# A change to a kernel

A Trainium2 kernel in raw Bass. Each change is traced through the code before it is run; then its result is given, and at the end why.

## The inputs

From the reference program:

~~~python
kernel_name = 'mk_prb_d1_jaxref_r4_5f0852'
~~~

The reference program's inputs, by name, type and shape:

~~~text
L0_attn_x: float32 [4, 512, 1024]
L0_attn_Wq: float32 [1024, 1024]
L0_attn_bq: float32 [1024]
L0_attn_Wk: float32 [1024, 1024]
L0_attn_bk: float32 [1024]
L0_attn_Wv: float32 [1024, 1024]
L0_attn_bv: float32 [1024]
L0_attn_Wo: float32 [1024, 1024]
L0_attn_bo: float32 [1024]
L0_ffn_gate_q: int32 [3584, 1024]
L0_ffn_gate_s: float32 [3584, 8]
L0_ffn_up_q: int32 [3584, 1024]
L0_ffn_up_s: float32 [3584, 8]
L0_ffn_down_q: int32 [1024, 3584]
L0_ffn_down_s: float32 [1024, 28]
~~~

## The kernel

This version passes the check below. Parts that the changes do not touch are left out, as marked.

~~~python
from contextlib import ExitStack
import numpy as np
import concourse.bass as bass
from concourse import mybir
F32 = mybir.dt.float32
F16 = mybir.dt.float16
I32 = mybir.dt.int32
ALU = mybir.AluOpType
ACT = mybir.ActivationFunctionType
AX_X = mybir.AxisListType.X
P = 128
HI, LO = 0, 1
BANK = 512
def build(nc, x_in, Wq, bq, Wk, bk, Wv, bv, Wo, bo, gate_q, gate_s, up_q, up_s, down_q, down_s, out):
    B, S, H = x_in.shape
    T = B * S
    KT = H // P
    DH = 32
    NH = H // DH
    TG = P // DH
    GROUPS = P // TG
    INTER = gate_q.shape[0]
    NI = INTER // P
    TT = T // P
    HALF = T // 2
    CHUNK = T // 4
    CT = CHUNK // P
    EPS = 1e-5
    THRESH = 0.001
    INV_SQRT_D = float(np.float32(1.0 / np.sqrt(DH)))
    W_SCALE = 64.0
    W_UNSCALE = 1.0 / W_SCALE
# ... lines 33 to 35 left out
    ctx_dram = nc.dram_tensor("ctx_scratch", [TT, P, 2, KT, P], F16).ap()
    xt_dram = nc.dram_tensor("xt_scratch", [TT, P, 2, KT, P], F16).ap()
    with ExitStack() as whole:
        def sem(name):
            return whole.enter_context(nc.semaphore(name))
        def sb(stack, name, shape, dt):
            return stack.enter_context(nc.sbuf_tensor(name, shape, dt))
        ident32 = sb(whole, "ident32", [P, P], F32)
        ident16 = sb(whole, "ident16", [P, P], F16)
        bias_o = sb(whole, "bias_o", [P, KT], F32)
        psum = whole.enter_context(nc.psum_tensor("banks", [P, 8, BANK], F32))
# ... lines 47 to 58 left out
                turned = sb(s2, "turned", [P, 3, P * NH], F16)
                probs_t = sb(s2, "probs_t", [P, GROUPS * P], F16)
                stacks = sb(s2, "stacks", [P, 3, NH, 4 * DH], F16)
                s_c = sb(s2, "s_c", [P, GROUPS, DH], F32)
                p_c = sb(s2, "p_c", [P, GROUPS, DH], F32)
                p_stack = sb(s2, "p_stack", [P, GROUPS, 4, DH], F16)
                ctx_32 = sb(s2, "ctx_32", [P, KT, P], F32)
                ctx_parts = sb(s2, "ctx_parts", [P, 2, KT, P], F16)
        LOWER = 74 * 1024
# ... lines 68 to 97 left out
        w_turned = sem("w_turned")
# ... lines 99 to 108 left out
        xn_ready = sem("xn_ready")
        x_turned = sem("x_turned")
        x_hi = sem("x_hi")
        x_lo = sem("x_lo")
        xt_stored = sem("xt_stored")
        unit_done = sem("unit_done")
        unit_copied = sem("unit_copied")
        unit_hi = sem("unit_hi")
        unit_lo = sem("unit_lo")
        batch_done = sem("batch_done")
        batch_out = [sem("batch_out_act"), sem("batch_out_dve")]
        s_done = sem("s_done")
        s_out = sem("s_out")
        row_max = sem("row_max")
        shifted = sem("shifted")
        exp_done = sem("exp_done")
        mask_done = sem("mask_done")
        sum_done = sem("sum_done")
        recip_done = sem("recip_done")
        norm_done = sem("norm_done")
        p_hi = sem("p_hi")
        p_lo = sem("p_lo")
        pv_done = sem("pv_done")
# ... lines 132 to 159 left out
        tail_added = sem("tail_added")
        res_loaded = [sem(f"res_loaded{k}") for k in range(4)]
        y_stored = sem("y_stored")
        anchors = sem("anchors")
        def anchor(eng):
            eng.sem_inc(anchors, 1)
        block = whole.enter_context(nc.Block())
        GATE, UP, DOWN = 0, 1, 2
        Q, K, V = 0, 1, 2
        STEPS = [["T0"], ["T1"], ["T2"], ["T3"], ["T4"], ["T5"], ["T6", "T7"], ["S0"], ["S1"], ["S2"],
                 ["S3"], ["T8"], ["T9"], ["T10"], ["T11"], ["X"], [], [], [], ["T12"], ["T13", "V0"],
                 ["T14", "V1"], ["T15", "V2"], ["V3"]]
        QUARTERS = len(STEPS)
        STATS_AT, ROOT_AT, NORM_AT, SHIFT_AT, EXP_AT, MASK_AT, DIVIDE_AT, P_AT = 6, 8, 9, 10, 11, 12, 13, 15
        CONTEXT_AT = 2
        LAST_UNITS = (QUARTERS - 2) // 2
        def walk(eng, first, body):
            first()
            body(1)
            with eng.Fori(2, TT - 1) as i:
                body(i)
            body(TT - 1)
            body(TT)
        NEXT_NORM = 18
        def opening(weights, first_x, quarter, next_norm, next_x):
            for w in range(4):
                weights(w)
            first_x()
            for w in range(4, 3 * KT):
                weights(w)
                quarter(w - 4)
                if w == NEXT_NORM:
                    next_norm()
            next_x()
            for s in range(3 * KT - 4, 3 * KT):
                quarter(s)
        def steps_of(i, s):
            for name in STEPS[s]:
                kind, n = name[0], int(name[1:] or 0)
                if kind == "X":
                    if not isinstance(i, int) or i + 1 < TT:
                        yield kind, n
                else:
                    yield kind, n
        def wo_half(part, n2):
            n, k = n2 // 2, 4 * (n2 % 2)
            return wo_t[:, part, k:k + 4, n * P:(n + 1) * P]
        def wo_bank():
            return psum[:, 1, :].rearrange("p (k r) -> p k r", r=P)
        def output_bank(n):
            return n % 2 if n > KT else 0
        def projects(i):
            return not (isinstance(i, int) and i == TT)
        def wait_pos(eng, s, value):
            if not isinstance(value, int) or value > 0:
                eng.wait_ge(s, value)
        BATCH_BANK = 2
        def pair(n):
            return psum[:, 4 + 2 * n:6 + 2 * n, :].rearrange("p b c -> p (b c)")
        X_TURN = 4
        def turn_of(w):
            return w if w < X_TURN else w + 1
        def rows_landed(w):
            return 16 * (w // 4 + 1) + 48 * max(0, w // 4 + 1 - 2 * KT // 4)
        def weight_pair(w):
            n = (4, 6, 2)[turn_of(w) % 3]
            return psum[:, n:n + 2, :].rearrange("p b c -> p (b c)")
        def x_pair(i):
            return pair(1) if isinstance(i, int) and i < 2 else pair(0)
        def batch_bank(m):
            return psum[:, BATCH_BANK + m % 2, :].bitcast(F16)
        def s_pair(k):
            return k % 2
        def v_pair(k):
            return (k + 1) % 2
        def block_copies(j, k, rs, engine_copy, out_sem):
            src = pair(v_pair(k)).rearrange("p (g c) -> p g c", c=P)
            for r in rs:
                for h4 in range(TG):
                    s_ap = src[r * DH:(r + 1) * DH, :, r * DH:(r + 1) * DH]\
                        .rearrange("p g (a h) -> p h a g", h=TG)[:, h4, :, :]
                    d_ap = ctx_32[h4 * DH:(h4 + 1) * DH, :, :]\
                        .rearrange("p a (g r) -> p r a g", r=TG)[:, r, :, 8 * k:8 * k + 8]
                    last = engine_copy(d_ap, s_ap)
            last.then_inc(out_sem, 1)
        def unit_view(u):
            return unit32[:, u % 2, :].rearrange("p (h d) -> p h d", d=DH)
        def stack_view(u, part):
            mat, x0 = u // 2, (u % 2) * (NH // 2)
            places = ((0, 1) if part == HI else (2, 3)) if mat == 0 else ((0, 2) if part == HI else (1, 3))
            return [stacks[:, mat, x0:x0 + NH // 2, n * DH:(n + 1) * DH] for n in places]
        def batch_dest(eng, j, m):
            if m < 8:
                wait_pos(eng, s_done, j * 4)
            else:
                wait_pos(eng, pv_done, j * 4)
            if m >= 12:
                return probs_t[:, (m - 12) * 8 * P:(m - 11) * 8 * P]
            return turned[:, m // 4, :].rearrange("p (t x) -> p t x", x=NH)[:, :, 8 * (m % 4):8 * (m % 4) + 8]
        def batch_source(m):
            return batch_bank(m) if m >= 12 else batch_bank(m).rearrange("p (x t) -> p t x", t=P)
        FIRST_DOWN = 20
        EARLY = 16 - FIRST_DOWN // 2
        def downs(t, idx):
            if idx % 2:
                return
            if idx >= FIRST_DOWN and has_prev(t):
                yield 1, (idx - FIRST_DOWN) // 2
            if idx < FIRST_DOWN and not (isinstance(t, int) and t < 2):
                yield 2, EARLY + idx // 2
        def downs_before(t, idx):
            if idx > FIRST_DOWN:
                return 16 * (t - 1) + (idx - FIRST_DOWN + 1) // 2
            if isinstance(t, int) and t < 2:
                return 0
            return 16 * (t - 2) + (EARLY + (idx + 1) // 2)
        def adds_to(idx):
            return idx - 2 * (1 + idx // 16)
        def has_prev(t):
            return not (isinstance(t, int) and t == 0)
        def has_next(t):
            return not (isinstance(t, int) and t == NI - 1)
        OUT = -1
        LEAD = 11
        TAIL = [(NI - 2, d) for d in range(EARLY, 16)] + [(NI - 1, d) for d in range(LEAD)]
# ... lines 285 to 287 left out
        def by_pool(item):
            return item[1] % 3 == (1 if item[0] == OUT else 0)
        TAIL_FROM = 16 * (NI - 2) + EARLY
        TAIL_POOL = [item for item in TAIL if by_pool(item)]
        TAIL_FAST = [item for item in TAIL if not by_pool(item)]
        def made_by(items, half):
            return 1 + max(n for n, (t, d) in enumerate(items) if t == NI - 1 and d // 8 == half)
        TURN_UP, TURN_DOWN, TURN_GATE = 5, 11, 25
        AFTER_TURN = {(TURN_UP + 1) // 2 + EARLY, (TURN_DOWN + 1) // 2 + EARLY, (TURN_GATE + 1 - FIRST_DOWN) // 2}
        def halves_of(d):
            return (1, 0) if d in AFTER_TURN else (0, 1)
        CONV_DOWN, CONV_GATE, CONV_UP = 7, 21, 27
        LAST_USE = (30, 31, 29)
        def gu_pair(n):
            return psum[:, 2 * n:2 * n + 2, :].rearrange("p b c -> p (b c)")
        def turned_weights(mat, t):
            if mat == DOWN:
                return down_t[:, :, :, :].rearrange("p a k o -> p (a k o)")[:, bass.ds((t % 2) * KT * P, KT * P)]
            return gu_t[:, mat, :, :].rearrange("p k o -> p (k o)")
        h_flat = h_parts.rearrange("p a b c d -> p (a b c d)")
        def h_part(t, half, part):
            return h_flat[:, bass.ds((t % 2) * (4 * HALF) + (half * 2 + part) * HALF, HALF)]
        def tiles(eng, body):
            body(0)
            body(1)
            with eng.Fori(2, NI - 1) as t:
                body(t)
            body(NI - 1)
        @block.tensor
        def _(pe):
            mm, turn = nc.tensor.matmul, nc.tensor.transpose
            pe.wait_ge(const_ready, 2)
            def weights(w):
# ... lines 321 to 328 left out
                for k in range(KT):
                    last = turn(weight_pair(w)[:, k * P:(k + 1) * P], w_rows[:, w % 4, k * P:(k + 1) * P],
                                ident32[:])
                last.then_inc(w_turned, 1)
            def turn_x(i):
                pe.wait_ge(xn_ready, i + 1)
# ... lines 335 to 352 left out
                for k in ks:
                    for n, (wp, xp) in enumerate(((HI, HI), (LO, HI), (HI, LO))):
                        at = (i % 2) * (2 * KT * P) + (xp * KT + k) * P
                        last = mm(psum[:, u % 2, :], xt_tile[:, :, :].rearrange("p a b -> p (a b)")[:, bass.ds(at, P)],
                                  wt[:, u // 2, wp, k, (u % 2) * BANK:(u % 2 + 1) * BANK],
                                  start=(k == 0 and n == 0), stop=(k == KT - 1 and n == 2))
                if s % 4 == 3:
                    last.then_inc(unit_done, 1)
            def batch(j, m):
                if m < 12 and m % 4 == 0:
                    pe.wait_ge(unit_lo, j * 6 + (2 * (m // 4) + 2))
                if m >= 12:
                    pe.wait_ge(p_lo, j * 4 + (m - 12 + 1))
                wait_pos(pe, batch_out[m % 2], j * 8 + m // 2)
                for n in range(8):
                    x = 8 * (m % 4) + n
                    src = stacks[:, m // 4, x, :] if m < 12 else p_stack[:, x, :, :].rearrange("p a b -> p (a b)")
                    last = turn(batch_bank(m)[:, n * P:(n + 1) * P], src, ident16[:])
                last.then_inc(batch_done, 1)
            def scores(j, k):
                if k == 0:
                    pe.wait_ge(batch_out[0], j * 8 + 4)
                    pe.wait_ge(batch_out[1], j * 8 + 4)
                    wait_pos(pe, pv_out[0], j * 4)
                    wait_pos(pe, pv_out[1], j * 4)
                elif k >= 2:
                    pe.wait_ge(s_out, j * 4 + (k - 1))
                for n in range(8):
                    at = (8 * k + n) * P
                    last = mm(pair(s_pair(k))[:, n * P:(n + 1) * P], turned[:, Q, at:at + P],
                              turned[:, K, at:at + P], start=True, stop=True)
                last.then_inc(s_done, 1)
            def head_products(j, k):
                if k == 0:
                    pe.wait_ge(batch_out[0], j * 8 + 6)
                    pe.wait_ge(batch_out[1], j * 8 + 6)
                    pe.wait_ge(s_out, j * 4 + 4)
                elif k == 1:
                    if not isinstance(j, int):
                        pe.wait_ge(x_lo, j + 3)
                        pe.wait_ge(x_hi, j + 3)
                    else:
                        pe.wait_ge(x_lo, min(j + 3, TT))
                        pe.wait_ge(x_hi, min(j + 3, TT))
                else:
                    pe.wait_ge(pv_out[0], j * 4 + (k - 1))
                    pe.wait_ge(pv_out[1], j * 4 + (k - 1))
                pe.wait_ge(batch_out[k % 2], j * 8 + (6 + k // 2 + 1))
                for n in range(8):
                    at = (8 * k + n) * P
                    last = mm(pair(v_pair(k))[:, n * P:(n + 1) * P], turned[:, V, at:at + P],
                              probs_t[:, at:at + P], start=True, stop=True)
                last.then_inc(pv_done, 1)
            def first_quarter(s):
                pe.wait_ge(w_hi, 4 * (s // 4) + 4)
                pe.wait_ge(w_lo, 4 * (s // 4) + 4)
                project(0, s)
            def turn_wo(n2):
                n, half = n2 // 2, n2 % 2
                pe.wait_ge(wo_loaded[n % 2], 16 * (n // 2 + 1))
                if n2 == 0:
                    pe.wait_ge(unit_copied, TT * 6)
                else:
                    pe.wait_ge(wo_hi, n2)
                    pe.wait_ge(wo_lo, n2)
                for k in range(4):
                    last = turn(psum[:, 1, k * P:(k + 1) * P],
                                wo_rows[:, n % 2, (4 * half + k) * P:(4 * half + k + 1) * P], ident32[:])
                last.then_inc(wo_turned, 1)
            def output_unit(n, ks):
# ... lines 423 to 436 left out
                if ks[-1] == KT - 1:
                    last.then_inc(proj_done, 1)
            def tile_2(i):
                for s in range(QUARTERS):
                    if projects(i):
                        project(i, s)
                    else:
                        if s < 2 * KT:
                            turn_wo(s)
                        if s >= 2:
                            output_unit(s // 2 - 1, range(4 * (s % 2), 4 * (s % 2) + 4))
                    for kind, n in steps_of(i, s):
                        if kind == "X":
                            turn_x(i + 1)
                        elif kind == "T":
                            batch(i - 1, n)
                        elif kind == "S":
                            scores(i - 1, n)
                        else:
                            head_products(i - 1, n)
            walk(pe, lambda: opening(weights, lambda: turn_x(0), first_quarter, lambda: None,
                             lambda: turn_x(1)), tile_2)
            def turn_q(mat, t, downs_made):
                pe.wait_ge(q_conv[mat], t + 1)
                wait_pos(pe, down_copied, 2 * downs_made - 1)
                bank = psum[:, 6, :].bitcast(F16)
                for k in range(KT):
                    last = turn(bank[:, k * P:(k + 1) * P], q_16[:, mat, k * P:(k + 1) * P], ident16[:])
                last.then_inc(q_turned[mat], 1)
            for n in range(LAST_UNITS, 4 * KT):
                if n == 4 * KT - 1:
                    pe.wait_ge(pv_out[0], TT * 4)
                    pe.wait_ge(pv_out[1], TT * 4)
                    turn_q(GATE, 0, 0)
                    pe.wait_ge(q_ready[GATE], 1)
# ... lines 472 to 489 left out
            def down_operands(t, d):
                if d == 0:
                    pe.wait_ge(q_ready[DOWN], t + 1)
                if d % 8 == 0:
                    pe.wait_ge(h_lo, t * 2 + (d // 8 + 1))
            def down_half(bank, t, d, c):
                half, ho = d // 8, d % 8
                weights = down_t[:, :, :, :].rearrange("p a k o -> p (a k o)")
                for part in (HI, LO):
                    at = (t % 2) * (4 * HALF) + ((half * 2 + part) * HALF + c * BANK)
                    last = mm(psum[:, bank, :], weights[:, bass.ds((t % 2) * (KT * P) + ho * P, P)],
                              h_flat[:, bass.ds(at, BANK)], start=(part == HI), stop=(part == LO))
                return last
            def down(t, d, n, order, order_before, turned=None):
                down_operands(t, d)
                for c in order:
                    wait_pos(pe, down_copied, 2 * n + (order_before.index(c) - 1))
                    if c == 0 and turned:
                        pe.wait_ge(q_ready[turned[0]], turned[1])
                    down_half(6 + c, t, d, c).then_inc(down_done, 1)
            pe.wait_ge(proj_out, 4 * KT)
# ... lines 511 to 531 left out
            def turn_out(u, pair_at, done, halves):
                for k in range(KT):
                    last = turn(psum[:, pair_at + k // 4, (k % 4) * P:(k % 4 + 1) * P],
                                acc[:, u // 8, k, (u % 8) * P:(u % 8 + 1) * P], ident32[:])
                    if k == KT - 1 or (halves and k == KT // 2 - 1):
                        last.then_inc(done, 1)
# ... lines 538 to 562 left out
        def _(act):
            run = nc.scalar.activation
            def weights(w):
                act.wait_ge(w_turned, w + 1)
                run(wt[:, w // KT, HI, :, (w % KT) * P:(w % KT + 1) * P],
                    weight_pair(w).rearrange("p (k r) -> p k r", r=P), ACT.Copy,
                    scale=W_SCALE).then_inc(w_hi, 1)
            def root(i):
                act.wait_ge(ln_var, i + 1)
                run(ln_small[:, 3:4], ln_small[:, 2:3], ACT.Sqrt).then_inc(ln_std, 1)
            def x_part(i):
                act.wait_ge(x_turned, i + 1)
                wait_pos(act, xt_stored, i * 16 - 16)
                wait_pos(act, unit_done, i * 6 - 6)
                flat = xt_tile[:, :, :].rearrange("p a b -> p (a b)")
                run(flat[:, bass.ds((i % 2) * (2 * KT * P), KT * P)], x_pair(i), ACT.Copy).then_inc(x_hi, 1)
            def unit_part(i, u):
                act.wait_ge(unit_copied, i * 6 + (u + 1))
                if not isinstance(i, int) or i:
                    act.wait_ge(batch_done, i * 16 + (4 * (u // 2) - 12))
                dst, src = stack_view(u, HI), unit_view(u)
                for n in range(2):
                    last = run(dst[n], src, ACT.Copy)
                last.then_inc(unit_hi, 1)
            def batch_copy(j, m):
                act.wait_ge(batch_done, j * 16 + (m + 1))
                dst = batch_dest(act, j, m)
                run(dst, batch_source(m), ACT.Copy).then_inc(batch_out[0], 1)
            def scores_out(j, k):
                act.wait_ge(s_done, j * 4 + (k + 1))
                if k == 0:
                    wait_pos(act, mask_done, j)
                src = pair(s_pair(k)).rearrange("p (g c) -> p g c", c=P)
                for r in range(TG):
                    last = run(s_c[r * DH:(r + 1) * DH, 8 * k:8 * k + 8, :],
                               src[r * DH:(r + 1) * DH, :, r * DH:(r + 1) * DH], ACT.Copy, scale=INV_SQRT_D)
                last.then_inc(s_out, 1)
            def exponentials(j):
                act.wait_ge(shifted, j + 1)
                run(p_c[:], p_c[:], ACT.Exp).then_inc(exp_done, 1)
            def prob_hi(j, q):
                if q == 0:
                    act.wait_ge(norm_done, j + 1)
                wait_pos(act, batch_done, j * 16 + (q - 3))
                for n in range(2):
                    last = run(p_stack[:, 8 * q:8 * q + 8, n, :], p_c[:, 8 * q:8 * q + 8, :], ACT.Copy)
                last.then_inc(p_hi, 1)
            def context_hi(j):
                act.wait_ge(pv_out[0], j * 4 + 4)
                act.wait_ge(pv_out[1], j * 4 + 4)
                wait_pos(act, ctx_stored, j * 16)
                run(ctx_parts[:, HI, :, :], ctx_32[:], ACT.Copy).then_inc(ctx_hi, 1)
            def head_copies(j, k):
                act.wait_ge(pv_done, j * 4 + (k + 1))
                if k == 0:
                    wait_pos(act, ctx_lo, j)
                block_copies(j, k, (0, 1), lambda d, s: run(d, s, ACT.Copy), pv_out[0])
            def wo_part(n2):
                act.wait_ge(wo_turned, n2 + 1)
                if n2 == 0:
                    act.wait_ge(unit_done, 6 * TT)
                run(wo_half(HI, n2), wo_bank(), ACT.Copy, scale=W_SCALE).then_inc(wo_hi, 1)
            def output_out(n):
                c, ho = n // KT, n % KT
                act.wait_ge(proj_done, n + 1)
                run(acc[:, c // 2, ho, (c % 2) * CHUNK:(c % 2 + 1) * CHUNK], psum[:, output_bank(n), :], ACT.Identity,
                    bias=bias_o[:, ho:ho + 1], scale=W_UNSCALE).then_inc(proj_out, 1)
            def tile_2(i):
                for s in range(QUARTERS):
                    if s == CONTEXT_AT and not (isinstance(i, int) and i == 1):
                        context_hi(i - 2)
                    if not projects(i):
                        if s < 2 * KT:
                            wo_part(s)
                        if s > 2 and s % 2:
                            output_out(s // 2 - 1)
                    for kind, n in steps_of(i, s):
                        if kind == "X":
                            x_part(i + 1)
                        elif kind == "T" and n % 2 == 0:
                            batch_copy(i - 1, n)
                        elif kind == "S":
                            scores_out(i - 1, n)
                        elif kind == "V":
                            head_copies(i - 1, n)
                    if s == ROOT_AT and (not isinstance(i, int) or i + 1 < TT):
                        root(i + 1)
                    if s == EXP_AT:
                        exponentials(i - 1)
                    if s == P_AT:
                        for q in range(4):
                            prob_hi(i - 1, q)
                    if s % 4 == 3 and projects(i):
                        unit_part(i, s // 4)
                if not projects(i):
                    context_hi(i - 1)
            root(0)
            def first_quarter(s):
                if s % 4 == 0 and s:
                    unit_part(0, s // 4 - 1)
                if s == QUARTERS - 1:
                    unit_part(0, 5)
            walk(act, lambda: opening(weights, lambda: x_part(0), first_quarter, lambda: root(1),
                              lambda: x_part(1)), tile_2)
            def conv(mat, t):
                act.wait_ge(q_loaded[mat], t * 16 + 16)
                wait_pos(act, q_turned[mat], t)
                run(q_16[:, mat, :], q_raw[:, mat, :], ACT.Copy).then_inc(q_conv[mat], 1)
            def keep(mat, t):
                act.wait_ge(q_turned[mat], t + 1)
                if mat == GATE:
                    wait_pos(act, gu_done, t * 32 - 16)
                if mat == UP:
                    wait_pos(act, gu_done, t * 32)
                if mat == DOWN:
                    wait_pos(act, down_done, t * 32 - 32)
                run(turned_weights(mat, t), psum[:, 6, :].bitcast(F16), ACT.Copy)\
                    .then_inc(q_ready[mat], 1)
            act.wait_ge(xt_stored, 16 * TT)
            act.wait_ge(ctx_lo, TT)
            for n in range(LAST_UNITS, 4 * KT):
                if n == 4 * KT - 4:
# ... lines 685 to 691 left out
            def first_group(t, mat, half):
                acc_of, scale = (g_acc, gate_scale) if mat == GATE else (u_acc, up_scale)
                act.wait_ge(gu_done, t * 32 + (16 * mat + half + 1))
                if mat == UP:
                    wait_pos(act, h_done, t * 2 + (half - 1))
                else:
                    wait_pos(act, silu_done, t * 2 + (half - 1))
                anchor(act)
                run(acc_of[:, half, :], gu_pair((16 * mat + half) % 3), ACT.Copy,
                    scale=scale[:, :, :].rearrange("p t k -> p (t k)")[:, bass.ds(t * KT, 1)]).then_inc(gu_first, 1)
            def silu(t, half):
                act.wait_ge(gu_added, t * 28 + (12 + half + 1))
                wait_pos(act, h_lo, t * 2 + (half - 1))
                wait_pos(act, h_hi, t * 2 + (half - 1))
                run(h_sb[:, half, :], g_acc[:, half, :], ACT.Silu).then_inc(silu_done, 1)
            def hidden_hi(t, half):
                act.wait_ge(h_done, t * 2 + (half + 1))
                run(h_part(t, half, HI), h_sb[:, half, :], ACT.Copy).then_inc(h_hi, 1)
            def down_copy(t, d, n, order):
                scale = 1.0
                if not (isinstance(t, int) and t == OUT):
                    scale = down_scale[:, :, :].rearrange("p h t -> p (h t)")[:, bass.ds(t + (d % 8) * NI, 1)]
                act.wait_ge(down_added, n + 1)
                buffer = (n if isinstance(n, int) else d) % 2
                for m, c in enumerate(order):
                    act.wait_ge(down_done, 2 * n + (m + 1))
                    anchor(act)
                    run(down_tmp[:, buffer, c * BANK:(c + 1) * BANK], psum[:, 6 + c, :], ACT.Copy, scale=scale)\
                        .then_inc(down_copied, 1)
# ... lines 721 to 750 left out
        def _(dve):
            v = nc.vector
            def layer_stats(i):
                dve.wait_ge(x_loaded, i * 16 + 16)
                for c in range(2):
                    v.bn_stats(stats[:, c, :], x_tile[:, c * 512:(c + 1) * 512]).then_inc(ln_stats, 1)
                dve.wait_ge(ln_stats, i * 2 + 2)
                anchor(dve)
                v.bn_aggr(ln_small[:, 0:2], stats[:, :, :]).then_inc(ln_mv, 1)
                dve.wait_ge(ln_mv, i + 1)
                v.tensor_scalar(ln_small[:, 2:3], ln_small[:, 1:2], EPS, None, ALU.add).then_inc(ln_var, 1)
            def layer_norm(i):
                dve.wait_ge(ln_std, i + 1)
                v.reciprocal(ln_small[:, 4:5], ln_small[:, 3:4]).then_inc(ln_rstd, 1)
                dve.wait_ge(ln_rstd, i + 1)
                v.tensor_scalar(x_tile[:], x_tile[:], ln_small[:, 0:1], ln_small[:, 4:5],
                                ALU.subtract, ALU.mult).then_inc(xn_ready, 1)
            def x_part(i):
                flat = xt_tile[:, :, :].rearrange("p a b -> p (a b)")
                dve.wait_ge(x_hi, i + 1)
                v.tensor_tensor(flat[:, bass.ds((i % 2) * (2 * KT * P) + KT * P, KT * P)], x_pair(i),
                                flat[:, bass.ds((i % 2) * (2 * KT * P), KT * P)], ALU.subtract).then_inc(x_lo, 1)
            def weights(w):
                at = slice((w % KT) * P, (w % KT + 1) * P)
                dve.wait_ge(w_hi, w + 1)
                v.scalar_tensor_tensor(out=wt[:, w // KT, LO, :, at],
                                       in0=weight_pair(w).rearrange("p (k r) -> p k r", r=P), scalar=W_SCALE,
                                       in1=wt[:, w // KT, HI, :, at], op0=ALU.mult,
                                       op1=ALU.subtract).then_inc(w_lo, 1)
            def unit_copy(i, u):
                dve.wait_ge(unit_done, i * 6 + (u + 1))
                wait_pos(dve, unit_lo, i * 6 + (u - 1))
                v.scalar_tensor_tensor(out=unit32[:, u % 2, :], in0=psum[:, u % 2, :], scalar=W_UNSCALE,
                                       in1=bias_qkv[:, u // 2, (u % 2) * BANK:(u % 2 + 1) * BANK],
                                       op0=ALU.mult, op1=ALU.add).then_inc(unit_copied, 1)
            def batch_copy(j, m):
                dve.wait_ge(batch_done, j * 16 + (m + 1))
                dst = batch_dest(dve, j, m)
                v.tensor_copy(dst, batch_source(m)).then_inc(batch_out[1], 1)
            def over_heads(ap):
                return ap.rearrange("p (g a) -> p g a", a=1).broadcast_to((P, GROUPS, DH))
            def softmax_shift(j):
                dve.wait_ge(s_out, j * 4 + 4)
                v.tensor_reduce(sums[:, 0, :], s_c[:], AX_X, ALU.max).then_inc(row_max, 1)
                dve.wait_ge(row_max, j + 1)
                wait_pos(dve, p_lo, j * 4)
                v.tensor_tensor(p_c[:], s_c[:], over_heads(sums[:, 0, :]), ALU.subtract).then_inc(shifted, 1)
            def softmax_mask(j):
                dve.wait_ge(exp_done, j + 1)
                v.scalar_tensor_tensor(out=p_c[:], in0=s_c[:], scalar=THRESH, in1=p_c[:],
                                       op0=ALU.is_gt, op1=ALU.mult).then_inc(mask_done, 1)
                dve.wait_ge(mask_done, j + 1)
                v.tensor_reduce(sums[:, 1, :], p_c[:], AX_X, ALU.add).then_inc(sum_done, 1)
            def softmax_divide(j):
                dve.wait_ge(sum_done, j + 1)
                v.reciprocal(sums[:, 2, :], sums[:, 1, :]).then_inc(recip_done, 1)
                dve.wait_ge(recip_done, j + 1)
                v.tensor_tensor(p_c[:], p_c[:], over_heads(sums[:, 2, :]), ALU.mult).then_inc(norm_done, 1)
            def head_copies(j, k):
                dve.wait_ge(pv_done, j * 4 + (k + 1))
                if k == 0:
                    wait_pos(dve, ctx_lo, j)
                block_copies(j, k, (2, 3), lambda d, s: v.tensor_copy(d, s), pv_out[1])
            def wo_part(n2):
                dve.wait_ge(wo_hi, n2 + 1)
                v.scalar_tensor_tensor(out=wo_half(LO, n2), in0=wo_bank(), scalar=W_SCALE, in1=wo_half(HI, n2),
                                       op0=ALU.mult, op1=ALU.subtract).then_inc(wo_lo, 1)
            def tile_2(i):
                more = not isinstance(i, int) or i + 1 < TT
                for s in range(QUARTERS):
                    if s % 4 == 3 and projects(i):
                        unit_copy(i, s // 4)
                    if not projects(i) and s < 2 * KT:
                        wo_part(s)
                    for kind, n in steps_of(i, s):
                        if kind == "X":
                            x_part(i + 1)
                        elif kind == "T" and n % 2:
                            batch_copy(i - 1, n)
                        elif kind == "V":
                            head_copies(i - 1, n)
                    if s == STATS_AT and more:
                        layer_stats(i + 1)
                    if s == NORM_AT and more:
                        layer_norm(i + 1)
                    if s == SHIFT_AT:
                        softmax_shift(i - 1)
                    if s == MASK_AT:
                        softmax_mask(i - 1)
                    if s == DIVIDE_AT:
                        softmax_divide(i - 1)
            layer_stats(0)
            layer_norm(0)
            def first_quarter(s):
                if s == 4:
                    dve.wait_ge(bias_loaded, 4 * 16)
                    dve.wait_ge(bias_turned, 1)
                if s % 4 == 0 and s:
                    unit_copy(0, s // 4 - 1)
                if s == QUARTERS - 1:
                    unit_copy(0, 5)
            def next_norm():
                layer_stats(1)
                layer_norm(1)
# ... lines 855 to 870 left out
            def hidden(t, half):
                dve.wait_ge(silu_done, t * 2 + (half + 1))
                dve.wait_ge(gu_added, t * 28 + (26 + half + 1))
                v.tensor_tensor(h_sb[:, half, :], h_sb[:, half, :], u_acc[:, half, :], ALU.mult).then_inc(h_done, 1)
            def hidden_lo(t, half):
                dve.wait_ge(h_hi, t * 2 + (half + 1))
                v.tensor_tensor(h_part(t, half, LO), h_sb[:, half, :], h_part(t, half, HI), ALU.subtract)\
                    .then_inc(h_lo, 1)
            def tile(t):
                if has_prev(t):
                    hidden(t - 1, 0)
                    hidden(t - 1, 1)
                for idx in range(32):
                    if idx // 2 % 8:
                        add_group(t, idx)
                    if idx in (16, 17) and has_prev(t):
                        hidden_lo(t - 1, idx - 16)
# ... lines 888 to 906 left out
        def _(pool):
            g = nc.gpsimd
            g.memset(ident32[:], 0.0).then_inc(const_mem, 1)
            g.memset(ident16[:], 0.0).then_inc(const_mem, 1)
            pool.wait_ge(const_mem, 2)
            for m in (ident32, ident16):
# ... lines 913 to 915 left out
            g.tensor_copy(bias_qkv[:, 2, :].rearrange("p (d h) -> p d h", h=NH),
                          unit32[:, :, :].rearrange("p a n -> p (a n)").rearrange("p (h d) -> p d h", d=DH))\
                .then_inc(bias_turned, 1)
            def lo_part(dst, src, hi):
                return g.tensor_tensor(dst, src, hi, ALU.subtract)
            def unit_part(i, u):
                pool.wait_ge(unit_hi, i * 6 + (u + 1))
                src, hi = unit_view(u), stack_view(u, HI)
                for n in range(2):
                    last = lo_part(stack_view(u, LO)[n], src, hi[n])
                last.then_inc(unit_lo, 1)
            def prob_lo(j, q):
                pool.wait_ge(p_hi, j * 4 + (q + 1))
                at = slice(8 * q, 8 * q + 8)
                for n in range(2):
                    last = lo_part(p_stack[:, at, 2 + n, :], p_c[:, at, :], p_stack[:, at, n, :])
                last.then_inc(p_lo, 1)
            def context_lo(j):
                pool.wait_ge(ctx_hi, j + 1)
                lo_part(ctx_parts[:, LO, :, :], ctx_32[:], ctx_parts[:, HI, :, :]).then_inc(ctx_lo, 1)
            def tile_2(i):
                for s in range(QUARTERS):
                    if s == P_AT:
                        for q in range(4):
                            prob_lo(i - 1, q)
                    if s % 4 == 3 and projects(i):
                        unit_part(i, s // 4)
                context_lo(i - 1)
            def first_units():
                for u in range(6):
                    unit_part(0, u)
            walk(pool, first_units, tile_2)
            pool.sem_inc(down_added, 2)
            def add_down(at, half, ho):
                pool.wait_ge(down_copied, at * 2 + 2)
                pool.wait_ge(down_added, at + 1)
                buffer = (at if isinstance(at, int) else 8 * half + ho) % 2
                g.tensor_tensor(acc[:, half, ho, :], acc[:, half, ho, :], down_tmp[:, buffer, :],
                                ALU.add).then_inc(down_added, 1)
# ... lines 955 to 959 left out
            for n, (t, d) in enumerate(TAIL_POOL):
                at = TAIL_FROM + n
                if t == OUT:
                    pool.wait_ge(down_copied, at * 2 + 2)
                    pool.wait_ge(res_loaded[d // 4], 16)
                    g.tensor_tensor(x_res[:, d, :], x_res[:, d, :], down_tmp[:, at % 2, :], ALU.add)\
# ... lines 966 to 969 left out
        def _(sp):
            sp.dma_start(x_tile[:], x_rows[0:P, :]).then_inc(x_loaded, 16)
            def load_w(w):
                if w >= 4:
                    sp.wait_ge(w_turned, w - 3)
                if w < 2 * KT:
                    sp.dma_start(w_rows[:, w % 4, :], (Wq, Wk)[w // KT][(w % KT) * P:(w % KT + 1) * P, :])\
                        .then_inc(w_loaded[w % 4], 16)
                else:
                    by_dim = Wv.rearrange("(h d) k -> d h k", d=DH)
                    for n in range(TG):
                        sp.dma_start(w_rows[n * NH:(n + 1) * NH, w % 4, :], by_dim[(w % KT) * TG + n, :, :])\
                            .then_inc(w_loaded[w % 4], 16)
            def load_x(i):
                sp.wait_ge(x_turned, i)
                sp.dma_start(x_tile[:], x_rows[bass.ds(i * P, P), :]).then_inc(x_loaded, 16)
            def store_xt(i):
                sp.wait_ge(x_lo, i + 1)
                anchor(sp)
                src = xt_tile[:, :, :].rearrange("p a b -> p (a b)")[:, bass.ds((i % 2) * (2 * KT * P), 2 * KT * P)]
                sp.dma_start(xt_dram.rearrange("t p a k c -> t p (a k c)")[bass.ds(i, 1), :, :]
                             .rearrange("t p c -> (t p) c"), src).then_inc(xt_stored, 16)
            for w in range(8):
                load_w(w)
# ... lines 994 to 996 left out
            sp.dma_start(bias_o[:], bo.rearrange("(g p) -> p g", p=P),
                         allow_slow_non_contiguous=True).then_inc(bias_loaded, 16)
            for w in range(8, 3 * KT):
                load_w(w)
                if w == 12:
                    store_xt(0)
                    load_x(1)
            def store_context(j):
                sp.wait_ge(ctx_lo, j + 1)
                anchor(sp)
                sp.dma_start(ctx_dram.rearrange("t p a k c -> t p (a k c)")[bass.ds(j, 1), :, :]
                             .rearrange("t p c -> (t p) c"),
                             ctx_parts[:, :, :, :].rearrange("p a k c -> p (a k c)")).then_inc(ctx_stored, 16)
            def load_context(c):
                sp.dma_start(ctx_t[c % 2].rearrange("p t a k c -> p t (a k c)"),
                             ctx_dram[c * CT:(c + 1) * CT].rearrange("t p a k c -> p t (a k c)"))\
                    .then_inc(ctx_loaded[c % 2], 16)
            def load_wo(n):
                if n >= 2:
                    sp.wait_ge(wo_turned, 2 * (n - 1))
                sp.dma_start(wo_rows[:, n % 2, :], Wo[n * P:(n + 1) * P, :]).then_inc(wo_loaded[n % 2], 16)
            def tile_2(i):
                if not isinstance(i, int) or i + 1 < TT:
                    load_x(i + 1)
                    store_xt(i + 1)
                if not projects(i):
                    for n in range(2, KT):
                        load_wo(n)
                    sp.wait_ge(unit_done, 6 * TT)
                    load_context(1)
                if isinstance(i, int) and i == TT - 1:
                    sp.wait_ge(unit_done, 6 * (TT - 1) + 2)
                    load_wo(0)
                    load_wo(1)
                    sp.wait_ge(ctx_stored, 16 * 2 * CT)
                    load_context(0)
                store_context(i - 1)
            walk(sp, lambda: store_xt(1), tile_2)
            sp.wait_ge(ctx_stored, 16 * TT)
            sp.wait_ge(xt_stored, 16 * TT)
            sp.wait_ge(pv_done, 4 * TT)
            for dst, s_in in ((gate_scale, gate_s), (up_scale, up_s)):
                sp.dma_start(dst[:], s_in.rearrange("(t p) g -> p t g", p=P)).then_inc(scales_loaded, 16)
            sp.dma_start(down_scale[:], down_s.rearrange("(h p) t -> p h t", p=P)).then_inc(scales_loaded, 16)
            for c in range(4):
                if c < 2:
                    sp.wait_ge(proj_done, KT * (c + 1))
# ... lines 1044 to 1048 left out
            def load_q(mat, t):
                wait_pos(sp, q_conv[mat], t)
                anchor(sp)
                if mat == DOWN:
                    sp.dma_start(q_raw[:, DOWN, :].rearrange("p (h i) -> p h i", i=P),
                                 down_q[:, bass.ds(t * P, P)].rearrange("(h p) i -> p h i", p=P))\
                        .then_inc(q_loaded[mat], 16)
                else:
                    src = gate_q if mat == GATE else up_q
                    sp.dma_start(q_raw[:, mat, :], src[bass.ds(t * P, P), :]).then_inc(q_loaded[mat], 16)
            for mat in (GATE, UP, DOWN):
                load_q(mat, 0)
# ... lines 1061 to 1068 left out
            for u in range(TT):
# ... lines 1070 to 1073 left out
                sp.dma_start(out_rows[u * P:(u + 1) * P, :], x_res[:, u, :]).then_inc(y_stored, 16)
            sp.wait_ge(y_stored, 16 * TT)
_INS = ["L0_attn_x", "L0_attn_Wq", "L0_attn_bq", "L0_attn_Wk", "L0_attn_bk", "L0_attn_Wv", "L0_attn_bv",
        "L0_attn_Wo", "L0_attn_bo", "L0_ffn_gate_q", "L0_ffn_gate_s", "L0_ffn_up_q", "L0_ffn_up_s",
        "L0_ffn_down_q", "L0_ffn_down_s"]
_OUTS = [((4, 512, 1024), "float32")]
def kernel(**inputs):
# ... lines 1081 to 1086 left out
    for name in _INS:
        a = _np.ascontiguousarray(inputs[name])
        arrays[f"in_{name}_dram"] = a
        args.append(nc.dram_tensor(f"in_{name}_dram", a.shape, _mybir.dt.from_np(a.dtype), kind="ExternalInput").ap())
    for i, (shape, dtype) in enumerate(_OUTS):
        dt = _mybir.dt.from_np(_np.dtype(dtype))
        args.append(nc.dram_tensor(f"out_{i}_dram", shape, dt, kind="ExternalOutput").ap())
# ... lines 1094 to 1098 left out
~~~

## The check

Each version is built for the chip and then run in the instruction-level simulator with its race detector on. The run must end, and the outputs must be finite and agree with the reference within bounds. A version can fail by a data race, a semaphore race, a deadlock, NaN or inf, wrong values, a read of memory that it has not written, or a refusal by the build. The simulator fills memory that was never written with NaN and refuses most reads of bytes that still belong to an earlier tile.

## Change 1, to the kernel above

~~~diff
--- before.py
+++ after.py
@@ -115,6 +115,8 @@
         unit_copied = sem("unit_copied")
         unit_hi = sem("unit_hi")
         unit_lo = sem("unit_lo")
+        k_turned = sem("k_turned")
+        p_turned = [sem(f"p_turned{k}") for k in range(4)]
         batch_done = sem("batch_done")
         batch_out = [sem("batch_out_act"), sem("batch_out_dve")]
         s_done = sem("s_done")
@@ -166,11 +168,10 @@
         block = whole.enter_context(nc.Block())
         GATE, UP, DOWN = 0, 1, 2
         Q, K, V = 0, 1, 2
-        STEPS = [["T0"], ["T1"], ["T2"], ["T3"], ["T4"], ["T5"], ["T6", "T7"], ["S0"], ["S1"], ["S2"],
-                 ["S3"], ["T8"], ["T9"], ["T10"], ["T11"], ["X"], [], [], [], ["T12"], ["T13", "V0"],
-                 ["T14", "V1"], ["T15", "V2"], ["V3"]]
+        STEPS = [["T0"], ["T1"], ["T2"], ["T3"], [], ["S0"], ["S1"], ["S2"], ["S3"], ["T4"], ["T5"], ["T6"],
+                 ["T7"], [], ["X"], [], [], [], [], ["V0"], ["V1"], ["V2"], ["V3"], []]
         QUARTERS = len(STEPS)
-        STATS_AT, ROOT_AT, NORM_AT, SHIFT_AT, EXP_AT, MASK_AT, DIVIDE_AT, P_AT = 6, 8, 9, 10, 11, 12, 13, 15
+        STATS_AT, ROOT_AT, NORM_AT, SHIFT_AT, EXP_AT, MASK_AT, DIVIDE_AT, P_AT = 4, 6, 7, 8, 9, 10, 11, 13
         CONTEXT_AT = 2
         LAST_UNITS = (QUARTERS - 2) // 2
         def walk(eng, first, body):
@@ -248,16 +249,18 @@
             mat, x0 = u // 2, (u % 2) * (NH // 2)
             places = ((0, 1) if part == HI else (2, 3)) if mat == 0 else ((0, 2) if part == HI else (1, 3))
             return [stacks[:, mat, x0:x0 + NH // 2, n * DH:(n + 1) * DH] for n in places]
+        k_turns = turned[:, K, :].rearrange("p (x t) -> p x t", t=P)
+        def batch_matrix(m):
+            return Q if m < 4 else V
         def batch_dest(eng, j, m):
-            if m < 8:
+            if batch_matrix(m) == Q:
                 wait_pos(eng, s_done, j * 4)
             else:
                 wait_pos(eng, pv_done, j * 4)
-            if m >= 12:
-                return probs_t[:, (m - 12) * 8 * P:(m - 11) * 8 * P]
-            return turned[:, m // 4, :].rearrange("p (t x) -> p t x", x=NH)[:, :, 8 * (m % 4):8 * (m % 4) + 8]
+            return turned[:, batch_matrix(m), :].rearrange("p (t x) -> p t x", x=NH)\
+                [:, :, 8 * (m % 4):8 * (m % 4) + 8]
         def batch_source(m):
-            return batch_bank(m) if m >= 12 else batch_bank(m).rearrange("p (x t) -> p t x", t=P)
+            return batch_bank(m).rearrange("p (x t) -> p t x", t=P)
         FIRST_DOWN = 20
         EARLY = 16 - FIRST_DOWN // 2
         def downs(t, idx):
@@ -359,20 +362,18 @@
                 if s % 4 == 3:
                     last.then_inc(unit_done, 1)
             def batch(j, m):
-                if m < 12 and m % 4 == 0:
-                    pe.wait_ge(unit_lo, j * 6 + (2 * (m // 4) + 2))
-                if m >= 12:
-                    pe.wait_ge(p_lo, j * 4 + (m - 12 + 1))
-                wait_pos(pe, batch_out[m % 2], j * 8 + m // 2)
+                mat = batch_matrix(m)
+                if m % 4 == 0:
+                    pe.wait_ge(unit_lo, j * 6 + (2 * mat + 2))
+                wait_pos(pe, batch_out[m % 2], j * 4 + m // 2)
                 for n in range(8):
-                    x = 8 * (m % 4) + n
-                    src = stacks[:, m // 4, x, :] if m < 12 else p_stack[:, x, :, :].rearrange("p a b -> p (a b)")
-                    last = turn(batch_bank(m)[:, n * P:(n + 1) * P], src, ident16[:])
+                    last = turn(batch_bank(m)[:, n * P:(n + 1) * P], stacks[:, mat, 8 * (m % 4) + n, :], ident16[:])
                 last.then_inc(batch_done, 1)
             def scores(j, k):
                 if k == 0:
-                    pe.wait_ge(batch_out[0], j * 8 + 4)
-                    pe.wait_ge(batch_out[1], j * 8 + 4)
+                    pe.wait_ge(batch_out[0], j * 4 + 2)
+                    pe.wait_ge(batch_out[1], j * 4 + 2)
+                    pe.wait_ge(k_turned, j * 16 + 16)
                     wait_pos(pe, pv_out[0], j * 4)
                     wait_pos(pe, pv_out[1], j * 4)
                 elif k >= 2:
@@ -380,12 +381,12 @@
                 for n in range(8):
                     at = (8 * k + n) * P
                     last = mm(pair(s_pair(k))[:, n * P:(n + 1) * P], turned[:, Q, at:at + P],
-                              turned[:, K, at:at + P], start=True, stop=True)
+                              k_turns[:, :, TG * (8 * k + n):TG * (8 * k + n + 1)], start=True, stop=True)
                 last.then_inc(s_done, 1)
             def head_products(j, k):
                 if k == 0:
-                    pe.wait_ge(batch_out[0], j * 8 + 6)
-                    pe.wait_ge(batch_out[1], j * 8 + 6)
+                    pe.wait_ge(batch_out[0], j * 4 + 4)
+                    pe.wait_ge(batch_out[1], j * 4 + 4)
                     pe.wait_ge(s_out, j * 4 + 4)
                 elif k == 1:
                     if not isinstance(j, int):
@@ -397,7 +398,7 @@
                 else:
                     pe.wait_ge(pv_out[0], j * 4 + (k - 1))
                     pe.wait_ge(pv_out[1], j * 4 + (k - 1))
-                pe.wait_ge(batch_out[k % 2], j * 8 + (6 + k // 2 + 1))
+                pe.wait_ge(p_turned[k], j * 16 + 16)
                 for n in range(8):
                     at = (8 * k + n) * P
                     last = mm(pair(v_pair(k))[:, n * P:(n + 1) * P], turned[:, V, at:at + P],
@@ -578,24 +579,26 @@
                 run(flat[:, bass.ds((i % 2) * (2 * KT * P), KT * P)], x_pair(i), ACT.Copy).then_inc(x_hi, 1)
             def unit_part(i, u):
                 act.wait_ge(unit_copied, i * 6 + (u + 1))
-                if not isinstance(i, int) or i:
-                    act.wait_ge(batch_done, i * 16 + (4 * (u // 2) - 12))
+                if u // 2 == K:
+                    wait_pos(act, k_turned, i * 16)
+                elif not isinstance(i, int) or i:
+                    act.wait_ge(batch_done, i * 8 + (2 * (u // 2) - 4))
                 dst, src = stack_view(u, HI), unit_view(u)
                 for n in range(2):
                     last = run(dst[n], src, ACT.Copy)
                 last.then_inc(unit_hi, 1)
             def batch_copy(j, m):
-                act.wait_ge(batch_done, j * 16 + (m + 1))
+                act.wait_ge(batch_done, j * 8 + (m + 1))
                 dst = batch_dest(act, j, m)
                 run(dst, batch_source(m), ACT.Copy).then_inc(batch_out[0], 1)
             def scores_out(j, k):
                 act.wait_ge(s_done, j * 4 + (k + 1))
                 if k == 0:
                     wait_pos(act, mask_done, j)
-                src = pair(s_pair(k)).rearrange("p (g c) -> p g c", c=P)
+                src = pair(s_pair(k)).rearrange("p (g h r) -> p g r h", r=TG, h=NH)
                 for r in range(TG):
                     last = run(s_c[r * DH:(r + 1) * DH, 8 * k:8 * k + 8, :],
-                               src[r * DH:(r + 1) * DH, :, r * DH:(r + 1) * DH], ACT.Copy, scale=INV_SQRT_D)
+                               src[r * DH:(r + 1) * DH, :, r, :], ACT.Copy, scale=INV_SQRT_D)
                 last.then_inc(s_out, 1)
             def exponentials(j):
                 act.wait_ge(shifted, j + 1)
@@ -603,7 +606,7 @@
             def prob_hi(j, q):
                 if q == 0:
                     act.wait_ge(norm_done, j + 1)
-                wait_pos(act, batch_done, j * 16 + (q - 3))
+                wait_pos(act, p_turned[q], j * 16)
                 for n in range(2):
                     last = run(p_stack[:, 8 * q:8 * q + 8, n, :], p_c[:, 8 * q:8 * q + 8, :], ACT.Copy)
                 last.then_inc(p_hi, 1)
@@ -784,7 +787,7 @@
                                        in1=bias_qkv[:, u // 2, (u % 2) * BANK:(u % 2 + 1) * BANK],
                                        op0=ALU.mult, op1=ALU.add).then_inc(unit_copied, 1)
             def batch_copy(j, m):
-                dve.wait_ge(batch_done, j * 16 + (m + 1))
+                dve.wait_ge(batch_done, j * 8 + (m + 1))
                 dst = batch_dest(dve, j, m)
                 v.tensor_copy(dst, batch_source(m)).then_inc(batch_out[1], 1)
             def over_heads(ap):
@@ -1007,6 +1010,25 @@
                 sp.dma_start(ctx_dram.rearrange("t p a k c -> t p (a k c)")[bass.ds(j, 1), :, :]
                              .rearrange("t p c -> (t p) c"),
                              ctx_parts[:, :, :, :].rearrange("p a k c -> p (a k c)")).then_inc(ctx_stored, 16)
+            def turn_k(i):
+                if isinstance(i, int) and i == 0:
+                    sp.wait_ge(w_turned, 3 * KT)
+                sp.wait_ge(unit_lo, i * 6 + (2 * K + 2))
+                anchor(sp)
+                wait_pos(sp, s_done, i * 4)
+                anchor(sp)
+                sp.dma_start_transpose(k_turns, stacks[:, K, :, :].rearrange("p x c -> p (x c)"))\
+                    .then_inc(k_turned, 16)
+            def turn_probs(j, q):
+                sp.wait_ge(p_lo, j * 4 + (q + 1))
+                if q == 0:
+                    anchor(sp)
+                    wait_pos(sp, pv_done, j * 4)
+                anchor(sp)
+                at = slice(8 * q, 8 * q + 8)
+                sp.dma_start_transpose(probs_t[:, :].rearrange("p (g c) -> p g c", c=P)[:, at, :],
+                                       p_stack[:, at, :, :].rearrange("p g n h -> p (g n h)"))\
+                    .then_inc(p_turned[q], 16)
             def load_context(c):
                 sp.dma_start(ctx_t[c % 2].rearrange("p t a k c -> p t (a k c)"),
                              ctx_dram[c * CT:(c + 1) * CT].rearrange("t p a k c -> p t (a k c)"))\
@@ -1018,7 +1040,14 @@
             def tile_2(i):
                 if not isinstance(i, int) or i + 1 < TT:
                     load_x(i + 1)
+                if not isinstance(i, int) or i > 1:
+                    store_context(i - 2)
+                if not isinstance(i, int) or i + 1 < TT:
                     store_xt(i + 1)
+                for q in range(4):
+                    turn_probs(i - 1, q)
+                if projects(i):
+                    turn_k(i)
                 if not projects(i):
                     for n in range(2, KT):
                         load_wo(n)
@@ -1030,8 +1059,11 @@
                     load_wo(1)
                     sp.wait_ge(ctx_stored, 16 * 2 * CT)
                     load_context(0)
-                store_context(i - 1)
-            walk(sp, lambda: store_xt(1), tile_2)
+            def first_tile():
+                turn_k(0)
+                store_xt(1)
+            walk(sp, first_tile, tile_2)
+            store_context(TT - 1)
             sp.wait_ge(ctx_stored, 16 * TT)
             sp.wait_ge(xt_stored, 16 * TT)
             sp.wait_ge(pv_done, 4 * TT)
~~~

### Trace

1. Hunks in diff order.
 - New semaphores `k_turned` and `p_turned[0..3]`.
 - `STEPS` is reordered to T0-T3 at s=0-3, S0-S3 at 5-8, T4-T7 at 9-12, X at 14 and V0-V3 at 19-22. It still has 24 entries. The `*_AT` constants other than `CONTEXT_AT` move earlier, with `P_AT` at 13.
 - `k_turns` is a view of `turned[:, K]`. `batch_matrix`, `batch_dest` and `batch_source` now cover only Q and V, so there are 8 batches per tile.
 - PE: `batch`, `scores` and `head_products` get new counts, and scores read `k_turns` strided.
 - ACT: `unit_part`, `batch_copy` and `prob_hi` get new waits, and `scores_out` a new source view.
 - DVE: `batch_copy` counts by 8.
 - SP: new `turn_k` and `turn_probs`, `store_context` moved and delayed by a tile, and a new `first_tile`.

2. Sizes: T = 4*512 = 2048, TT = 16, KT = 8, NH = 32, TG = 4, GROUPS = 32. `QUARTERS` = 24 and `LAST_UNITS` = 11, both unchanged. `walk` runs `first`, tile 1, tiles 2 to 14 in the loop, tile 15, then tile 16, where `projects` is false.

3. Are the DMA transposes legal? The operands are F16, on 128 partitions, SBUF to SBUF, and issued from SP. The Trainium skill's DMA page asks for HWDGE, an SBUF destination, 2-byte elements and partitions in multiples of 16. All hold. That page also warns of two transposing streams in flight together; every transpose here is issued from SP, so there is one stream.

4. Values of K. The transpose gives `k_turns[c, x, t]` = stack x, column c, row t. Group g takes t in 4g..4g+3 for all x, so its columns run (h, r). `scores_out` reads `"p (g h r) -> p g r h"` and picks r for output partitions r*32..r*32+31. Q columns are (t, x), so those partitions are token r. The diagonal blocks match. For probabilities, `"p g n h -> p (g n h)"` puts (n h) on partitions per g, as the removed PE transposes of `p_stack[:, x, :, :]` did.

5. Batch counts. `batch(j, m)` waits `batch_out[m % 2] >= j*4 + m//2`: at j=0, m=2 this is 1, from m=0; at j=1, m=0 it is 4, all even copies of tile 0. `unit_part` for Q waits `i*8 - 4`, the four Q batches of tile i-1, and for V `i*8`, all eight. For K it waits `k_turned >= i*16`, which is `turn_k(i-1)` landed. Overwriting of `stacks` is covered in all three cases.

6. Reads of the new destinations. `scores(j,0)` waits `k_turned >= j*16+16`. `head_products(j,k)` waits `p_turned[k] >= j*16+16`, and `p_turned[k]` has just one DMA per tile. Can two DMAs share `k_turned` in flight? `turn_k(i)` waits `s_done >= i*4`, which comes from scores that waited for the previous transpose in full, so no. The next `turn_probs` waits `pv_done >= j*4` at q=0 and the later q follow on SP. `p_stack` reuse by ACT waits `p_turned[q] >= j*16`. These are all ordered.

7. PSUM. Batches stay on banks 2 and 3. Scores use pairs 0 and 1 and wait for `pv_out >= j*4`; V0 on pair 1 waits `s_out >= j*4+4`; V1 on pair 0 waits `x_lo`. X at s=14 still follows S3 and precedes V1. The waits inside `turn_x` are left out, so nothing is concluded from them.

8. Start of SP. `first_tile` issues `turn_k(0)`: `w_turned >= 24`, then `unit_lo >= 4`. PE reaches both in `opening` without needing `store_xt(1)`: `x_part(1)` needs no `xt_stored` above 0, and `load_x(1)` went out at w=12. This start runs through.

9. Middle tile, i=5. SP: `load_x(6)`, `store_context(3)` waiting `ctx_lo >= 4`, `store_xt(6)` waiting `x_lo >= 7`, `turn_probs(4, q)`, then `turn_k(5)` waiting `unit_lo >= 34`. `context_hi(3)` is issued by ACT at s=2 of tile 5 and needs `ctx_stored >= 48`, stored in SP's tile 4. X comes at s=14, probabilities at s=13, K units by s=15, and their users V0 at s=19 and scores of the next tile. No cycle here.

10. Tile 15 on SP: `store_context(13)`, `turn_probs(14, q)`, `turn_k(15)`, then `load_wo(0)`, `load_wo(1)`, and `load_context(0)` after `ctx_stored >= 128`. Fourteen contexts have been issued by then, so this passes. `wo_loaded[0]` and `wo_loaded[1]` each reach 16.

11. Tile 16 on SP. The order is now `store_context(14)`, then `for q in range(4): turn_probs(i - 1, q)`, and only afterwards `for n in range(2, KT): load_wo(n)`. Does PE need `load_wo(2)` before the probabilities exist? `turn_probs(15, 0)` waits `p_lo >= 61`. Fifteen earlier tiles supply 60, so the 61st comes from `prob_lo(15, 0)`. That one waits `p_hi >= 61`, whose `prob_hi(15, 0)` waits `norm_done >= 16`; back through divide, mask, exp and shift, `softmax_shift(15)` waits `s_out >= 64`, and so all four `scores(15, k)`.

12. PE in tile 16 calls `turn_wo(s)` at the head of every quarter below 16. Quarters 0 to 3 use n=0 and n=1, both loaded. At s=4, `turn_wo(4)` has n=2 and waits `wo_loaded[0] >= 16*(2//2+1)` = 32. The second 16 comes only from `load_wo(2)`. S0 sits at s=5, behind this wait in PE program order.

13. The cycle: PE at s=4 waits for `load_wo(2)`; SP stands at `turn_probs(15, 0)` before `load_wo(2)`; that waits for `p_lo` 61; that needs scores(15), which PE issues from s=5. Could another line supply the count? In the printed code `wo_loaded` is raised only in `load_wo`. The SP lines left out after the walk come later in SP's program and cannot help. In the version before, `load_wo(2..7)` stood before `store_context(15)` and SP had no wait on tile 16's probabilities.

14. Other places: the second `context_hi(15)` in tile 16 needs `ctx_stored >= 240`, supplied by `store_context(14)`, issued before the blocked point. The final `store_context(15)` would be fine if reached.

15. Weighing: legality, layouts, counts and buffer reuse close on printed waits. The cycle in tile 16 occurs on every schedule, since both queues issue waits in program order and the counts are exact. No earlier race or refusal was found. The forecast is a deadlock in the last tile, with PE on `wo_loaded[0] >= 32` and SP on `p_lo >= 61`.

Verdict before the run: it deadlocks (chance of passing: 3 in 100).

### Result

The version deadlocked.

~~~text
DeadlockException: Deadlock detected!
simulate(): machine quiescent with 23 timeline(s) still parked — deadlock:
  core 0 I-1713: parked on SemWait { wait: SyncWait { sync_type: semaphore, id: 153, ant_name: Some("wo_loaded0"), wait_mode: sem_ge_imm, wait_value: Some(32), wait_reg: None }, receive_overhead_ns: 12 }
  core 0 I-4879: parked on SemWait { wait: SyncWait { sync_type: semaphore, id: 155, ant_name: Some("wo_turned"), wait_mode: sem_ge_imm, wait_value: Some(5), wait_reg: None }, receive_overhead_ns: 8 }
  core 0 I-6338: parked on SemWait { wait: SyncWait { sync_type: semaphore, id: 156, ant_name: Some("wo_hi"), wait_mode: sem_ge_imm, wait_value: Some(5), wait_reg: None }, receive_overhead_ns: 7 }
[cut]
~~~

## Trying a fix

Steps 11 to 13 found this cycle: `wo_loaded0` parked at 32 is `turn_wo(4)` lacking `load_wo(2)`, and the waits for 5 on `wo_turned` and `wo_hi` are its followers. SP must issue the Wo loads before `turn_probs(15, q)`. The printed message is cut.

~~~diff
--- before.py
+++ after.py
@@ -1045,8 +1045,4 @@
                 if not isinstance(i, int) or i + 1 < TT:
                     store_xt(i + 1)
-                for q in range(4):
-                    turn_probs(i - 1, q)
-                if projects(i):
-                    turn_k(i)
                 if not projects(i):
                     for n in range(2, KT):
@@ -1054,4 +1050,8 @@
                     sp.wait_ge(unit_done, 6 * TT)
                     load_context(1)
+                for q in range(4):
+                    turn_probs(i - 1, q)
+                if projects(i):
+                    turn_k(i)
                 if isinstance(i, int) and i == TT - 1:
                     sp.wait_ge(unit_done, 6 * (TT - 1) + 2)
~~~

In tile 16, `load_wo(7)` needs `wo_turned` at 12, reached at s=11, before any use of tile 15's probabilities; V0 comes at s=19, so `turn_probs(15, q)` can follow. `store_context(14)` needs only ACT's s=2, served by `load_wo(0)` and `load_wo(1)`. No count, buffer or earlier tile changes. The remaining risk is a race or wrong value in the last tile or behind it, or a left-out wait in `turn_x` or `output_unit`. Chance of passing: 85 in 100.

The patched version passed the check.

The pass confirms that the Wo loads ahead of `turn_probs(15, q)` end the cycle; the patched version was not run on a chip. The patch cures the fault and keeps the DMA transposes. It also puts `load_wo(7)`, `load_context(1)` and the `unit_done` wait of 96 before the transposes, more order than the cycle needs. On ACT `prob_hi(15, q)` follows `wo_part(13)`, and `turn_wo(13)` uses n=6, so only `load_wo(2)` to `load_wo(6)` must precede `turn_probs(15, q)`; "the Wo loads" before the run was too wide by `load_wo(7)`. No run tested the smaller move.

## Why change 1 failed

The deciding rule is the code's: each engine meets its waits in program order, and here the only increment stood behind a wait that depended on it. Before change 1, PE turned the probabilities itself, so SP reached `load_wo(2)` without waiting for tile 15's. A chip would hang too by the same counts; not run.

The trace in hindsight. Steps 11 to 13 decided it, and they hold. Step 7 left the waits of `turn_x` open, and step 13 set aside SP lines left out after the walk, correctly, because they come later in SP's program. The patched version keeps the transposes, layouts and counts examined in steps 3 to 10, so its pass settles them for the simulator only.

To carry over. When DMAs that wait on late results are added to an in-order issuing queue, check in every tile, a peeled last one included, which later DMAs on that queue the producer of those results needs first.
